# A change to a kernel

A Trainium2 kernel in raw Bass. Each change is traced through the code before it is run; then its result is given, and at the end why.

## The inputs

From the reference program:

~~~python
kernel_name = 'mk_prb_d2_jaxref_r8_fe89d1'
~~~

The reference program's inputs, by name, type and shape:

~~~text
L0_attn_x: float32 [32, 256, 128]
L0_attn_Wq: float32 [128, 128]
L0_attn_bq: float32 [128]
L0_attn_Wk: float32 [128, 128]
L0_attn_bk: float32 [128]
L0_attn_Wv: float32 [128, 128]
L0_attn_bv: float32 [128]
L0_attn_Wo: float32 [128, 128]
L0_attn_bo: float32 [128]
L0_attn_slopes: float32 [16]
L0_ffn_gate_w: float32 [128, 8]
L0_ffn_base_wgu: float32 [128, 704]
L0_ffn_base_wd: float32 [352, 128]
L0_ffn_exp_wgu: float32 [8, 128, 704]
L0_ffn_exp_wd: float32 [8, 352, 128]
L1_attn_Wq: float32 [128, 128]
L1_attn_bq: float32 [128]
L1_attn_Wk: float32 [128, 128]
L1_attn_bk: float32 [128]
L1_attn_Wv: float32 [128, 128]
L1_attn_bv: float32 [128]
L1_attn_Wo: float32 [128, 128]
L1_attn_bo: float32 [128]
L1_ffn_CB: float32 [128, 128]
L1_ffn_SCB: float32 [128]
L1_ffn_bias: float32 [128]
~~~

## The kernel

This version passes the check below.

~~~python
import numpy as np
from contextlib import ExitStack
import concourse.bass as bass
from concourse import mybir
BATCHES, SEQ, HID = 32, 256, 128
HEADS = 16
HEAD_DIM = HID // HEADS
INTER = 352
EXPERTS = 8
MLPS = EXPERTS + 1
QT = SEQ // 128
FT = -(-INTER // 128)
F_ROWS = [min(128, INTER - 128 * f) for f in range(FT)]
UNITS = MLPS * FT
TURNS = BATCHES - 1
EPS = 1e-5
DEPTH = 3
X_SCALE = 16.0
W_SCALE = 64.0
A_SCALE = 16.0
QK_SCALE = 32.0
SIGMA = QK_SCALE * QK_SCALE
GU_SCALE = X_SCALE * W_SCALE
Y_SCALE = A_SCALE * W_SCALE
STRIP = 64
PARTS = 8
MAX_ROW = PARTS * (HEAD_DIM - 1) + 3
FIELDS = (128, 128, EXPERTS, EXPERTS, HEADS, 3, 6)
HANDOVER = 15
def unit_of(w):
    u = (w - HANDOVER) % UNITS
    return u // FT, u % FT
ATTENTION = {
    0: ([], [("pv", 1, 3)], [("stats", 0, 0)]),
    1: ([("aggr", 0, 0), ("norm_ctx", 1, 3)], [("ctx_n", 1, 3), ("norm", 0, 0)], [("strips2", 1, 0)]),
    2: ([("max", 1, 0)], [("ctxT", 1, 0)], [("xn", 0, 0), ("exp", 0, 0)]),
    3: ([("max", 1, 1)], [("out", 1, 0)], [("exp", 0, 1)]),
    4: ([], [("pv", 0, 0)], [("hold", 1, 0), ("xT", 0, 0)]),
    5: ([("max", 1, 2)], [("exp", 0, 2)], [("norm_ctx", 0, 0)]),
    6: ([("ctx_n", 0, 0), ("max", 1, 3)], [("exp", 0, 3)], [("qk", 0, 0)]),
    7: ([], [("pv", 0, 1)], [("split_qk", 0, 0), ("v", 1, 0)]),
    8: ([("max", 1, 4)], [("exp", 0, 4)], [("norm_ctx", 0, 1), ("strips", 0, 0)]),
    9: ([("ctx_n", 0, 1), ("max", 1, 5)], [("exp", 0, 5)], [("router", 0, 0)]),
    10: ([("route", 0, 0)], [("pv", 0, 2), ("route", 0, 1)], [("split_x", 0, 0), ("route", 0, 2)]),
    11: ([("max", 1, 6), ("route", 0, 3)], [("exp", 0, 6), ("e2", 0, 0)], [("norm_ctx", 0, 2)]),
    12: ([("ctx_n", 0, 2), ("max", 1, 7), ("route", 0, 4)], [("exp", 0, 7), ("route", 0, 5)], [("route", 0, 6)]),
    13: ([("maxT", 1, 0)], [("pv", 0, 3), ("route", 0, 7)], [("strips2", 0, 0), ("route", 0, 8)]),
    14: ([("norm_ctx", 0, 3)], [("ctx_n", 0, 3)], []),
    15: ([("max", 0, 0)], [("ctxT", 0, 0)], [("exp", 1, 0)]),
    16: ([("max", 0, 1)], [("exp", 1, 1)], [("v", 0, 0), ("keep_x", 0, 0)]),
    17: ([], [("pv", 1, 0)], []),
    18: ([("max", 0, 2)], [("exp", 1, 2)], [("norm_ctx", 1, 0)]),
    19: ([("ctx_n", 1, 0), ("max", 0, 3)], [("out", 0, 0)], [("exp", 1, 3), ("start", 0, 0), ("load", 0, 0), ("stats", 1, 0)]),
    20: ([("aggr", 1, 0)], [("pv", 1, 1), ("norm", 1, 0)], [("xn", 1, 0)]),
    21: ([("max", 0, 4)], [("exp", 1, 4)], [("norm_ctx", 1, 1), ("ctx_n", 1, 1), ("xT", 1, 0)]),
    22: ([("max", 0, 5)], [("exp", 1, 5)], [("qk", 1, 0)]),
    23: ([], [("pv", 1, 2)], [("split_qk", 1, 0)]),
    24: ([("max", 0, 6)], [("exp", 1, 6)], [("norm_ctx", 1, 2), ("strips", 1, 0)]),
    25: ([("ctx_n", 1, 2), ("max", 0, 7)], [("exp", 1, 7)], [("dense", 1, 0)]),
    26: ([], [], [("maxT", 0, 0)]),
}
def order_of_stages():
    s = []
    for w in range(UNITS):
        before = [(w - k) % UNITS for k in range(4)]
        early, middle, late = ATTENTION[w]
        if unit_of(before[3])[1] == FT - 1:
            s.append(("y_read", 0, before[3]))
        up, gate = ("up", 0, w), ("gate_u", 0, before[1])
        s += [up, gate] if w else [gate, up]
        s += [("tanh", 0, w)] + early + [("gate_g", 0, w), ("high", 0, before[1]), ("low", 0, before[1])]
        s += middle + [("down", 0, before[2])] + late
    return s
STAGES = order_of_stages()
PIPE = ("up", "high", "tanh", "gate_g", "gate_u", "low", "down", "y_read")
def ahead_of_turns():
    keep, window = [], 0
    for s in STAGES:
        kind, l, n = s
        if kind in ("up",):
            window = n
        if kind in PIPE:
            u = (n - HANDOVER) % UNITS
            if n >= HANDOVER and window >= HANDOVER:
                keep.append(s)
        elif kind == "max" and l == 0:
            keep.append(s)
        elif l == 0 and kind in ("maxT", "stats", "aggr", "norm", "xn", "xT", "qk", "split_qk", "router", "route", "e2",
                                 "strips", "strips2", "v", "start", "load", "split_x", "keep_x"):
            keep.append(s)
    return keep
def with_weights(program):
    s, held, used = [], [], (UNITS - HANDOVER) // FT
    for stage in program:
        kind, _, n = stage
        if stage == ("xT", 0, 0):
            s += [("weights", 0, 0), ("slopes", 0, 0), ("slopes", 1, 0)]
        if kind == "up" and unit_of(n)[1] == 0:
            s.append(("weights", 0, unit_of(n)[0] + 1))
        if kind == "max":
            held.append(stage)
            s += [held.pop(0)] if len(held) > 2 else []
        else:
            s += held if kind == "maxT" else []
            s.append(stage)
    return s + [("weights", 0, m) for m in range(used + 1, MLPS)]
AHEAD = ahead_of_turns()
FIRST = with_weights(AHEAD)
FINAL = [s for s in STAGES if s not in AHEAD]
LAST = [s for s in STAGES if s[1] == 1 and s[0] in ("max", "exp", "pv", "norm_ctx", "ctx_n", "ctxT", "out", "hold", "v", "maxT", "strips2")]
END = [("pv", 1, 3), ("norm_ctx", 1, 3), ("ctx_n", 1, 3), ("ctxT", 1, 0), ("out", 1, 0)]
PROGRAMS = {"first": FIRST, "turn": STAGES, "final": FINAL, "last": LAST, "end": END}
MISC = ("xT", "qk", "v", "router", "maxT", "pv", "norm_ctx", "ctxT", "out", "dense")
RANK = {name: {s: n for n, s in enumerate(p)} for name, p in PROGRAMS.items()}
LINKS = {"stats": 1, "aggr": 1, "route": 1, "norm_ctx": 1, "split_x": 1}
class Signal:
    def __init__(self, sem, signals):
        self.sem, self.signals = sem, signals
        self.done, total = {}, {}
        for name, program in PROGRAMS.items():
            count, self.done[name] = 0, {}
            for s in program:
                count += signals(s)
                self.done[name][s] = count
            total[name] = count
        self.per = total["turn"]
        self.prime = self.per - total["first"]
        self.base, self.total = {"first": self.prime}, self.per * (TURNS + 1)
        for name in ("final", "last", "end"):
            self.base[name] = self.total
            self.total += total[name]
    def before(self, turn, here):
        return self.at(turn, here, here, self.signals(here))
    def at(self, turn, here, stage, short=0):
        name = turn if isinstance(turn, str) else "turn"
        rank = RANK[name]
        this = stage in rank and rank[stage] <= rank[here]
        if isinstance(turn, str):
            return self.base[name] + (self.done[name][stage] - short if this else 0)
        return (turn + (1 if this else 0)) * self.per + (self.done[name][stage] - short)
def of(*kinds, layer=None, number=1):
    return lambda s: number if s[0] in kinds and layer in (None, s[1]) else 0
def build(nc, x, w_mlp, w_sq, fields, b_row, k_rows, out):
    f32, f16, u32 = mybir.dt.float32, mybir.dt.float16, mybir.dt.uint32
    ALU, ACT, AX = mybir.AluOpType, mybir.ActivationFunctionType, mybir.AxisListType
    with ExitStack() as ctx:
        def sb(name, shape, dt=f32):
            return ctx.enter_context(nc.sbuf_tensor(name, shape, dt))
        def sem(name):
            return ctx.enter_context(nc.semaphore(name))
        w32 = sb("w32", [128, MLPS, 2 * INTER + FT * 128])
        wgu = sb("wgu", [128, 2, MLPS, 2, INTER], f16)
        wd = sb("wd", [128, 2, MLPS, FT, 128], f16)
        wsq = sb("wsq", [128, 8, 128])
        small = sb("small", [128, sum(FIELDS)])
        starts = [sum(FIELDS[:n]) for n in range(len(FIELDS))]
        ident, cbs, gates, iota, slope_cols, part_mask, bcol = (small[:, s:s + n] for s, n in zip(starts, FIELDS))
        slope32 = slope_cols.rearrange("p (l h) -> p l h", l=2)
        bcols = sb("bcols", [128, 4])
        brow = sb("brow", [128, 4, 128])
        bv_cols = sb("bv_cols", [128, 2, 128])
        slope_rest, slope_row = sb("slope_rest", [128, 2, HEADS // 2]), sb("slope_row", [128, 2, HEADS // 2])
        slope_part = sb("slope_part", [128, 3, 2, HEADS // 2], f16)
        x_in = sb("x_in", [128, QT, HID])
        acc = sb("acc", [128, QT, HID])
        x_mid = sb("x_mid", [128, QT, HID])
        res1 = sb("res1", [128, QT, HID])
        res_hold = sb("res_hold", [128, QT, HID])
        y_out = sb("y_out", [128, QT, HID])
        x16 = [sb("x16_late", [128, 2, SEQ], f16), sb("x16_early", [128, 2, SEQ], f16)]
        both = lambda name, shape, dt=f32: [sb(f"{name}{l}", shape, dt) for l in (0, 1)]
        stats, mv, rstd = both("stats", [128, QT, 6]), both("mv", [128, QT, 2]), both("rstd", [128, QT])
        var = both("var", [128, QT])
        minus_half = sb("minus_half", [128, QT])
        xn, xs = both("xn", [128, QT, HID]), both("xs", [128, SEQ])
        qk32, qk16 = both("qk32", [128, 2, SEQ]), both("qk16", [128, 2, 2, SEQ], f16)
        strips1, strips2 = both("strips1_", [128, 2, HEADS // 2, SEQ], f16), both("strips2_", [128, 2, HEADS // 2, SEQ], f16)
        V = both("V", [128, QT, HEADS, 32])
        row_max, max_t = both("row_max", [128, QT, HEADS]), both("max_t", [HEADS, SEQ], f16)
        ctx_n, ctx_t = both("ctx_n", [128, QT, HID]), both("ctx_t", [128, SEQ])
        prob = sb("prob", [128, 2, QT, 2, 2, SEQ])
        pv_sb = sb("pv_sb", [128, 2, SEQ])
        rden = sb("rden", [128, 2, QT, 4])
        tanh_sb, gated = sb("tanh_sb", [128, FT, SEQ]), sb("gated", [128, FT, SEQ])
        a32 = sb("a32", [128, DEPTH, SEQ])
        a16 = sb("a16", [128, DEPTH, 2, SEQ], f16)
        y_sb = sb("y_sb", [128, QT, HID])
        logit = sb("logit", [128, QT, EXPERTS])
        top = sb("top", [128, QT, 8])
        topi = sb("topi", [128, QT, 8], u32)
        topf = sb("topf", [128, QT, 2])
        gap, e2, den = sb("gap", [128, QT]), sb("e2", [128, QT]), sb("den", [128, QT])
        w12 = sb("w12", [128, QT, 2])
        pick = sb("pick", [128, 2, QT, EXPERTS])
        cw_next = sb("cw_next", [128, QT, EXPERTS])
        cw = sb("cw", [128, QT, EXPERTS])
        ps_max = ctx.enter_context(nc.psum_tensor("ps_max", [128, 2, 2, SEQ], f32))
        ps_exp = ctx.enter_context(nc.psum_tensor("ps_exp", [128, 2, 2, SEQ], f32))
        ps_gu = [ctx.enter_context(nc.psum_tensor(f"ps_gu{n}", [128, 2, SEQ], f32)) for n in (0, 1)]
        ps_y = ctx.enter_context(nc.psum_tensor("ps_y", [128, 512], f32))
        ps_misc = ctx.enter_context(nc.psum_tensor("ps_misc", [128, 512], f32))
        scratch = [nc.dram_tensor(f"scratch{l}", [2, 2, 128, SEQ], f16, kind="Internal").ap() for l in (0, 1)]
        consts_in, x_first, cleared, rows_in = sem("consts_in"), sem("x_first"), sem("cleared"), sem("rows_in")
        weights_in = [sem(f"weights_in{m}") for m in range(MLPS)]
        slopes_ready, slopes_spread = sem("slopes_ready"), sem("slopes_spread")
        bv_spread, bv_out, biases_ready = sem("bv_spread"), sem("bv_out"), sem("biases_ready")
        weights_high, weights_split = sem("weights_high"), sem("weights_split")
        by_stage = []
        def signal(name, *kinds, layer=None, number=1):
            by_stage.append(Signal(sem(name), of(*kinds, layer=layer, number=number)))
            return by_stage[-1]
        misc_full = signal("misc_full", *MISC)
        misc_out = signal("misc_out", "ctx_n", *(k for k in MISC if k != "norm_ctx"))
        max_full = signal("max_full", "max", number=2)
        max_used = signal("max_used", "max", number=2)
        exp_full = signal("exp_full", "exp")
        exp_used = signal("exp_used", "exp")
        gu_full = signal("gu_full", "up")
        tanh_done = signal("tanh_done", "tanh")
        gated_done = signal("gated_done", "gate_g")
        a_done = signal("a_done", "gate_u")
        hi_done = signal("hi_done", "high")
        lo_done = signal("lo_done", "low")
        y_full = Signal(sem("y_full"), lambda s: int(s[0] == "down" and unit_of(s[2])[1] == FT - 1))
        by_stage.append(y_full)
        y_read = signal("y_read", "y_read")
        y_added = signal("y_added", "y_read")
        acc_set = signal("acc_set", "start")
        cw_set = signal("cw_set", "start")
        x_loaded = signal("x_loaded", "load", number=16)
        var_done = signal("var_done", "norm")
        rstd_done = signal("rstd_done", "norm")
        res_set = signal("res_set", "norm", layer=1)
        held = signal("held", "hold")
        normed = signal("normed", "xn")
        x_split = signal("x_split", "split_x")
        x_kept = signal("x_kept", "keep_x")
        qk_high = signal("qk_high", "split_qk")
        qk_low = signal("qk_low", "split_qk")
        qk_written = signal("qk_written", "split_qk", number=16)
        qk_read = [signal(f"qk_read{l}", "strips", layer=l, number=96) for l in (0, 1)]
        copied = [signal(f"copied{l}", "strips2", layer=l, number=16) for l in (0, 1)]
        max_read = [signal(f"max_read{l}", "maxT", layer=l, number=32) for l in (0, 1)]
        gap_ready = Signal(sem("gap_ready"), lambda s: int(s == ("route", 0, 1)))
        by_stage.append(gap_ready)
        e2_ready = signal("e2_ready", "e2")
        stored = signal("stored", "out", layer=1, number=16)
        dve_link = Signal(sem("dve_link"), lambda s: LINKS.get(s[0], 0))
        by_stage.append(dve_link)
        CONSTS = 16 * 3
        def run(engine, stage):
            for s in FIRST:
                stage(*s, "first")
            engine.wait_ge(weights_split, MLPS)
            for g in by_stage:
                engine.wait_ge(g.sem, g.per)
            with engine.Fori(0, TURNS) as i:
                for s in STAGES:
                    stage(*s, i)
            for name in ("final", "last", "end"):
                for g in by_stage:
                    engine.wait_ge(g.sem, g.base[name])
                for s in PROGRAMS[name]:
                    stage(*s, name)
        block = ctx.enter_context(nc.Block())
        @block.sync
        def _(sp):
            for g in by_stage:
                if g.prime:
                    sp.sem_inc(g.sem, g.prime)
            sp.dma_start(small[:, :], fields).then_inc(consts_in, 16)
            sp.dma_start(x_in[:, :, :], x[0]).then_inc(x_first, 16)
            sp.dma_start(brow[:, :, :], b_row).then_inc(consts_in, 16)
            sp.dma_start(wsq[:, :, :], w_sq).then_inc(consts_in, 16)
            for m in (0, 1):
                sp.dma_start(w32[:, m, :], w_mlp[:, m, :]).then_inc(weights_in[m], 16)
            for l in (0, 1):
                for strips in (strips1[l], strips2[l]):
                    sp.dma_start(strips[:, 1, :, :], k_rows).then_inc(rows_in, 16)
            for m in range(2, MLPS):
                sp.dma_start(w32[:, m, :], w_mlp[:, m, :]).then_inc(weights_in[m], 16)
            def number(value):
                return value if isinstance(value, int) else sp.to_reg(value)
            def wait_first(signal, turn, here, stage):
                value = signal.at(turn, here, stage)
                if not isinstance(value, int):
                    value = sp.to_reg(value)
                    sp.wait_ge(cleared, 1)
                sp.wait_ge(signal.sem, value)
            def stage(kind, l, n, turn):
                here = (kind, l, n)
                if kind == "load":
                    wait_first(acc_set, turn, here, ("start", 0, 0))
                    batch = 1 if isinstance(turn, str) else turn + 2
                    sp.dma_start(x_in[:, :, :], x[batch]).then_inc(x_loaded.sem, 16)
                elif kind == "split_qk":
                    sp.wait_ge(qk_low.sem, qk_low.at(turn, here, here))
                    sp.dma_start(scratch[l].rearrange("a s p t -> p a s t"), qk16[l][:, :, :, :]).then_inc(qk_written.sem, 16)
                elif kind == "strips":
                    through = number(max_full.at(turn, here, ("max", l, 7)))
                    written, kept = number(qk_written.at(turn, here, ("split_qk", l, 0))), number(copied[l].at(turn, here, ("strips2", l, 0)))
                    sp.wait_ge(max_full.sem, through)
                    sp.wait_ge(copied[l].sem, kept)
                    sp.wait_ge(qk_written.sem, written)
                    for side, halves in ((0, (0, 0, 1)), (1, (0, 1, 0))):
                        for r, half in enumerate(halves):
                            sp.dma_start(strips1[l][r:128:PARTS, side, :, :],
                                         scratch[l][half, side].rearrange("(g p) t -> p g t", p=16)).then_inc(qk_read[l].sem, 16)
                elif kind == "strips2":
                    through, there = number(exp_full.at(turn, here, ("exp", l, 7))), number(qk_read[l].at(turn, here, ("strips", l, 0)))
                    sp.wait_ge(exp_full.sem, through)
                    sp.wait_ge(qk_read[l].sem, there)
                    sp.dma_start(strips2[l][:, :, :, :], strips1[l][:, :, :, :]).then_inc(copied[l].sem, 16)
                elif kind == "maxT":
                    there, copy = number(misc_out.at(turn, here, here)), number(copied[l].at(turn, here, ("strips2", l, 0)))
                    sp.wait_ge(misc_out.sem, there)
                    sp.wait_ge(copied[l].sem, copy)
                    for j in (0, 1):
                        row = STRIP * j + MAX_ROW
                        sp.dma_start(strips2[l][row:row + 1, 0, :, :], max_t[l][j:HEADS:2, :]).then_inc(max_read[l].sem, 16)
                elif kind == "out" and l == 1:
                    wait_first(misc_out, turn, here, here)
                    batch = {"final": TURNS, "last": TURNS + 1, "end": TURNS + 2}[turn] if isinstance(turn, str) else turn
                    sp.dma_start(out[batch], y_out[:, :, :]).then_inc(stored.sem, 16)
            run(sp, stage)
            sp.wait_ge(stored.sem, stored.total)
            sp.wait_ge(qk_written.sem, qk_written.total)
        @block.gpsimd
        def _(pool):
            nc.gpsimd.memset(minus_half[:, :], -0.5).then_inc(cleared, 1)
            pool.wait_ge(cleared, 1)
            pool.wait_ge(biases_ready, 1)
            pool.wait_ge(x_first, 16)
            def stage(kind, l, n, turn):
                here = (kind, l, n)
                if kind == "low":
                    rows, b = F_ROWS[unit_of(n)[1]], n % DEPTH
                    pool.wait_ge(hi_done.sem, hi_done.at(turn, here, ("high", 0, n)))
                    nc.gpsimd.tensor_tensor(a16[:rows, b, 1, :], a32[:rows, b, :], a16[:rows, b, 0, :],
                                            ALU.subtract).then_inc(lo_done.sem, 1)
                elif kind == "norm":
                    pool.wait_ge(var_done.sem, var_done.at(turn, here, here))
                    nc.gpsimd.tensor_tensor(rstd[l][:, :], var[l][:, :], minus_half[:, :], ALU.pow).then_inc(rstd_done.sem, 1)
                    if l:
                        pool.wait_ge(held.sem, held.at(turn, here, ("hold", 1, 0)))
                        nc.gpsimd.tensor_tensor(res1[:, :, :], x_mid[:, :, :], brow[:, 1:2, :].to_broadcast([128, QT, HID]), ALU.add).then_inc(res_set.sem, 1)
                elif kind == "split_qk":
                    pool.wait_ge(qk_high.sem, qk_high.at(turn, here, here))
                    nc.gpsimd.tensor_tensor(qk16[l][:, 1], qk32[l][:, :, :], qk16[l][:, 0], ALU.subtract).then_inc(qk_low.sem, 1)
                elif kind == "start":
                    pool.wait_ge(misc_out.sem, misc_out.at(turn, here, ("out", 0, 0)))
                    if not isinstance(turn, str):
                        pool.wait_ge(x_loaded.sem, x_loaded.at(turn, here, ("load", 0, 0)))
                    nc.gpsimd.tensor_tensor(acc[:, :, :], x_in[:, :, :], brow[:, 0:1, :].to_broadcast([128, QT, HID]), ALU.add).then_inc(acc_set.sem, 1)
                elif kind == "y_read":
                    pool.wait_ge(y_read.sem, y_read.at(turn, here, here))
                    pool.wait_ge(acc_set.sem, acc_set.at(turn, here, ("start", 0, 0)))
                    pool.wait_ge(y_added.sem, y_added.before(turn, here))
                    nc.gpsimd.tensor_tensor(acc[:, :, :], acc[:, :, :], y_sb[:, :, :], ALU.add).then_inc(y_added.sem, 1)
            run(pool, stage)
        @block.scalar
        def _(act):
            act.wait_ge(biases_ready, 1)
            def stage(kind, l, n, turn):
                here = (kind, l, n)
                if kind == "high":
                    rows, b = F_ROWS[unit_of(n)[1]], n % DEPTH
                    act.wait_ge(a_done.sem, a_done.at(turn, here, ("gate_u", 0, n)))
                    nc.scalar.activation(a16[:rows, b, 0, :], a32[:rows, b, :], ACT.Copy).then_inc(hi_done.sem, 1)
                elif kind == "weights":
                    act.wait_ge(weights_in[n], 16)
                    nc.scalar.activation(wgu[:, 0, n].rearrange("p s f -> p (s f)"), w32[:, n, 0:2 * INTER], ACT.Copy, scale=W_SCALE)
                    nc.scalar.activation(wd[:, 0, n].rearrange("p f n -> p (f n)"), w32[:, n, 2 * INTER:], ACT.Copy,
                                         scale=W_SCALE).then_inc(weights_high, 1)
                elif kind == "tanh":
                    rows = F_ROWS[unit_of(n)[1]]
                    act.wait_ge(gu_full.sem, gu_full.at(turn, here, ("up", 0, n)))
                    nc.scalar.activation(tanh_sb[:rows, n % FT, :], ps_gu[n % 2][:rows, 0, :], ACT.Tanh,
                                         scale=0.5 / GU_SCALE).then_inc(tanh_done.sem, 1)
                elif kind == "y_read":
                    m = unit_of(n)[0]
                    act.wait_ge(y_full.sem, y_full.at(turn, here, ("down", 0, n)))
                    act.wait_ge(y_added.sem, y_added.before(turn, here))
                    if m:
                        act.wait_ge(cw_set.sem, cw_set.at(turn, here, ("start", 0, 0)))
                    for t in range(QT):
                        by = cw[:, t, m - 1:m] if m else 1.0 / Y_SCALE
                        last = nc.scalar.activation(y_sb[:, t, :], ps_y[:, 128 * t:128 * t + 128], ACT.Copy, scale=by)
                    last.then_inc(y_read.sem, 1)
                elif kind == "exp":
                    act.wait_ge(exp_full.sem, exp_full.at(turn, here, here))
                    nc.scalar.activation(prob[:, n // 2 % 2, n % 2], ps_exp[:, :, :, :], ACT.Exp,
                                         scale=1.0 / SIGMA).then_inc(exp_used.sem, 1)
                elif kind in ("xT", "qk", "v", "maxT", "pv", "ctxT"):
                    act.wait_ge(misc_full.sem, misc_full.at(turn, here, here))
                    if kind == "xT":
                        last = nc.scalar.activation(xs[l][:, :], ps_misc[:, 0:SEQ], ACT.Copy, scale=X_SCALE)
                    elif kind == "qk":
                        nc.scalar.activation(qk32[l][:, 0, :], ps_misc[:, 0:SEQ], ACT.Identity, bias=bcols[:, 2 * l:2 * l + 1],
                                             scale=QK_SCALE / X_SCALE / float(np.sqrt(HEAD_DIM)))
                        last = nc.scalar.activation(qk32[l][:, 1, :], ps_misc[:, SEQ:2 * SEQ], ACT.Identity,
                                                    bias=bcols[:, 2 * l + 1:2 * l + 2], scale=QK_SCALE / X_SCALE)
                    elif kind == "v":
                        last = nc.scalar.activation(V[l][:, :, :, 0:HEAD_DIM],
                                                    ps_misc[:, 0:QT * HID].rearrange("p (t h d) -> p t h d", t=QT, d=HEAD_DIM),
                                                    ACT.Copy, scale=1.0 / X_SCALE)
                    elif kind == "maxT":
                        last = nc.scalar.activation(max_t[l][:, :], ps_misc[0:HEADS, 0:SEQ], ACT.Copy, scale=-1.0 / SIGMA)
                    elif kind == "pv":
                        last = nc.scalar.activation(pv_sb[:, n % 2, :], ps_misc[:, 0:SEQ], ACT.Copy)
                    else:
                        last = nc.scalar.activation(ctx_t[l][:, :], ps_misc[:, 0:SEQ], ACT.Copy)
                    last.then_inc(misc_out.sem, 1)
                elif kind == "e2":
                    act.wait_ge(gap_ready.sem, gap_ready.at(turn, here, ("route", 0, 1)))
                    nc.scalar.activation(e2[:, :], gap[:, :], ACT.Exp).then_inc(e2_ready.sem, 1)
            run(act, stage)
        @block.vector
        def _(dve):
            def number(value):
                return value if isinstance(value, int) else dve.to_reg(value)
            def stage(kind, l, n, turn):
                here = (kind, l, n)
                def linked(stage, plain=False):
                    value = number(dve_link.at(turn, here, stage))
                    if plain:
                        dve.wait_ge(consts_in, CONSTS)
                    dve.wait_ge(dve_link.sem, value)
                if kind == "weights":
                    dve.wait_ge(weights_in[n], 16)
                    dve.wait_ge(weights_high, n + 1)
                    for lo, hi, src in ((wgu[:, 1, n].rearrange("p s f -> p (s f)"), wgu[:, 0, n].rearrange("p s f -> p (s f)"), w32[:, n, 0:2 * INTER]),
                                        (wd[:, 1, n].rearrange("p f n -> p (f n)"), wd[:, 0, n].rearrange("p f n -> p (f n)"), w32[:, n, 2 * INTER:])):
                        last = nc.vector.scalar_tensor_tensor(lo, src, W_SCALE, hi, op0=ALU.mult, op1=ALU.subtract)
                    last.then_inc(weights_split, 1)
                elif kind == "slopes":
                    dve.wait_ge(slopes_ready, 1)
                    for strips in (strips1[l], strips2[l]):
                        last = nc.vector.tensor_copy(strips[:, 0, :, :], slope_row[:, l, :].unsqueeze(2).to_broadcast([128, HEADS // 2, SEQ]))
                    last.then_inc(slopes_spread, 1)
                elif kind == "start":
                    dve.wait_ge(y_read.sem, y_read.at(turn, here, ("y_read", 0, HANDOVER - 1)))
                    linked(("route", 0, 8))
                    nc.vector.tensor_copy(cw[:, :, :], cw_next[:, :, :]).then_inc(cw_set.sem, 1)
                elif kind == "stats":
                    src = x_mid if l else x_in
                    if l:
                        dve.wait_ge(misc_out.sem, misc_out.at(turn, here, ("out", 0, 0)))
                    elif isinstance(turn, str):
                        dve.wait_ge(x_first, 16)
                    else:
                        dve.wait_ge(x_loaded.sem, x_loaded.at(turn, here, ("load", 0, 0)))
                    for t in range(QT):
                        last = nc.vector.bn_stats(stats[l][:, t, :], src[:, t, :])
                    last.then_inc(dve_link.sem, 1)
                elif kind == "aggr":
                    linked(("stats", l, 0), plain=True)
                    for t in range(QT):
                        last = nc.vector.bn_aggr(mv[l][:, t, :], stats[l][:, t, :])
                    last.then_inc(dve_link.sem, 1)
                elif kind == "norm":
                    linked(("aggr", l, 0))
                    nc.vector.tensor_scalar(var[l][:, :], mv[l][:, :, 1], EPS, None, ALU.add).then_inc(var_done.sem, 1)
                elif kind == "xn":
                    src = x_mid if l else x_in
                    dve.wait_ge(rstd_done.sem, rstd_done.at(turn, here, ("norm", l, 0)))
                    for t in range(QT):
                        last = nc.vector.tensor_scalar(xn[l][:, t, :], src[:, t, :], mv[l][:, t, 0:1], rstd[l][:, t:t + 1],
                                                       ALU.subtract, ALU.mult)
                    last.then_inc(normed.sem, 1)
                elif kind == "max":
                    a, t = n // 2, n % 2
                    dst = row_max[l][:, t, 4 * a:4 * a + 4].rearrange("p (g j) -> p j g", j=2)
                    for j in (0, 1):
                        dve.wait_ge(max_full.sem, max_full.at(turn, here, here, 1 - j))
                        nc.vector.tensor_reduce(dst[:, j], ps_max[:, j], axis=AX.X, op=ALU.max).then_inc(max_used.sem, 1)
                elif kind == "gate_g":
                    rows = F_ROWS[unit_of(n)[1]]
                    dve.wait_ge(tanh_done.sem, tanh_done.at(turn, here, ("tanh", 0, n)))
                    nc.vector.scalar_tensor_tensor(gated[:rows, n % FT, :], tanh_sb[:rows, n % FT, :], 1.0,
                                                   ps_gu[n % 2][:rows, 0, :], op0=ALU.add, op1=ALU.mult).then_inc(gated_done.sem, 1)
                elif kind == "gate_u":
                    rows = F_ROWS[unit_of(n)[1]]
                    dve.wait_ge(gated_done.sem, gated_done.at(turn, here, ("gate_g", 0, n)))
                    nc.vector.scalar_tensor_tensor(a32[:rows, n % DEPTH, :], gated[:rows, n % FT, :], 0.5 * A_SCALE / GU_SCALE ** 2,
                                                   ps_gu[n % 2][:rows, 1, :], op0=ALU.mult, op1=ALU.mult).then_inc(a_done.sem, 1)
                elif kind == "split_qk":
                    dve.wait_ge(misc_out.sem, misc_out.at(turn, here, ("qk", l, 0)))
                    nc.vector.tensor_copy(qk16[l][:, 0], qk32[l][:, :, :]).then_inc(qk_high.sem, 1)
                elif kind == "split_x":
                    dve.wait_ge(x_kept.sem, x_kept.at(turn, here, ("keep_x", 0, 0)))
                    dve.wait_ge(gu_full.sem, gu_full.at(turn, here, ("up", 0, UNITS - 1)))
                    dve.wait_ge(misc_out.sem, misc_out.at(turn, here, ("xT", 0, 0)))
                    nc.vector.tensor_copy(x16[0][:, 0, :], xs[0][:, :]).then_inc(dve_link.sem, 1)
                    linked(here)
                    nc.vector.tensor_tensor(x16[0][:, 1, :], xs[0][:, :], x16[0][:, 0, :], ALU.subtract).then_inc(x_split.sem, 1)
                elif kind == "keep_x":
                    dve.wait_ge(gu_full.sem, gu_full.at(turn, here, ("up", 0, HANDOVER - 1)))
                    dve.wait_ge(x_split.sem, x_split.at(turn, here, ("split_x", 0, 0)))
                    nc.vector.tensor_copy(x16[1][:, :, :], x16[0][:, :, :]).then_inc(x_kept.sem, 1)
                elif kind == "router":
                    dve.wait_ge(misc_full.sem, misc_full.at(turn, here, here))
                    nc.vector.tensor_scalar(logit[:, :, :], ps_misc[:, 0:QT * EXPERTS].rearrange("p (t e) -> p t e", t=QT),
                                            1.0 / X_SCALE, None, ALU.mult).then_inc(misc_out.sem, 1)
                elif kind == "route":
                    if n:
                        linked(("route", 0, n - 1))
                    if n == 0:
                        value = number(misc_out.at(turn, here, ("router", 0, 0)))
                        dve.wait_ge(consts_in, CONSTS)
                        dve.wait_ge(misc_out.sem, value)
                        for t in range(QT):
                            last = nc.vector.max(top[:, t, :], logit[:, t, :])
                    elif n == 1:
                        nc.vector.tensor_tensor(gap[:, :], top[:, :, 1], top[:, :, 0], ALU.subtract).then_inc(gap_ready.sem, 1)
                        for t in range(QT):
                            last = nc.vector.max_index(topi[:, t, :], top[:, t, :], logit[:, t, :])
                    elif n == 2:
                        last = nc.vector.tensor_copy(topf[:, :, :], topi[:, :, 0:2])
                    elif n == 3:
                        last = nc.vector.tensor_tensor(pick[:, :, :, :], iota[:, :].unsqueeze(1).unsqueeze(1).to_broadcast([128, 2, QT, EXPERTS]),
                                                       topf[:, :, :].rearrange("p t c -> p c t").unsqueeze(3).to_broadcast([128, 2, QT, EXPERTS]),
                                                       ALU.is_equal)
                    elif n == 4:
                        dve.wait_ge(e2_ready.sem, e2_ready.at(turn, here, ("e2", 0, 0)))
                        last = nc.vector.tensor_scalar(den[:, :], e2[:, :], 1.0, Y_SCALE, ALU.add, ALU.mult)
                    elif n == 5:
                        last = nc.vector.reciprocal(w12[:, :, 0], den[:, :])
                    elif n == 6:
                        last = nc.vector.tensor_tensor(w12[:, :, 1], e2[:, :], w12[:, :, 0], ALU.mult)
                    elif n == 7:
                        last = nc.vector.tensor_tensor(pick[:, :, :, :], pick[:, :, :, :],
                                                       w12[:, :, :].rearrange("p t c -> p c t").unsqueeze(3).to_broadcast([128, 2, QT, EXPERTS]),
                                                       ALU.mult)
                    else:
                        last = nc.vector.tensor_tensor(cw_next[:, :, :], pick[:, 0], pick[:, 1], ALU.add)
                    last.then_inc(dve_link.sem, 1)
                elif kind == "norm_ctx":
                    dve.wait_ge(misc_full.sem, misc_full.at(turn, here, here))
                    src = ps_misc[:, 0:QT * 128].rearrange("p (t h d) -> p t h d", t=QT, d=32)
                    nc.vector.reciprocal(rden[:, n % 2], src[:, :, :, HEAD_DIM]).then_inc(dve_link.sem, 1)
                elif kind == "ctx_n":
                    linked(("norm_ctx", l, n))
                    src = ps_misc[:, 0:QT * 128].rearrange("p (t h d) -> p t h d", t=QT, d=32)
                    dst = ctx_n[l][:, :, 32 * n:32 * n + 32].rearrange("p t (h d) -> p t h d", d=HEAD_DIM)
                    nc.vector.tensor_tensor(dst, src[:, :, :, 0:HEAD_DIM], rden[:, n % 2].unsqueeze(3).to_broadcast([128, QT, 4, HEAD_DIM]),
                                            ALU.mult).then_inc(misc_out.sem, 1)
                elif kind == "hold":
                    dve.wait_ge(misc_out.sem, misc_out.at(turn, here, ("out", 1, 0)))
                    nc.vector.tensor_copy(res_hold[:, :, :], res1[:, :, :]).then_inc(held.sem, 1)
                elif kind in ("out", "dense"):
                    dve.wait_ge(misc_full.sem, misc_full.at(turn, here, here))
                    src = ps_misc[:, 0:QT * HID].rearrange("p (t d) -> p t d", t=QT)
                    if kind == "dense":
                        dve.wait_ge(res_set.sem, res_set.at(turn, here, ("norm", 1, 0)))
                        last = nc.vector.tensor_tensor(res1[:, :, :], src, res1[:, :, :], ALU.add)
                    elif l == 0:
                        dve.wait_ge(y_added.sem, y_added.at(turn, here, ("y_read", 0, HANDOVER - 1)))
                        last = nc.vector.tensor_tensor(x_mid[:, :, :], src, acc[:, :, :], ALU.add)
                    else:
                        dve.wait_ge(held.sem, held.at(turn, here, ("hold", 1, 0)))
                        dve.wait_ge(stored.sem, stored.before(turn, here))
                        last = nc.vector.tensor_tensor(y_out[:, :, :], src, res_hold[:, :, :], ALU.add)
                    last.then_inc(misc_out.sem, 1)
            chain = sem("setup_chain")
            done = [0]
            def then(ins):
                done[0] += 1
                ins.then_inc(chain, 1)
                dve.wait_ge(chain, done[0])
            for tile in (res1[:, :, :], res_hold[:, :, :], ctx_n[1][:, :, :], xs[1][:, :]):
                nc.vector.memset(tile, 0.0)
            nc.vector.memset(prob[:, :, :, :, :, :], 1.0)
            for l in (0, 1):
                last = nc.vector.memset(V[l][:, :, :, :], 0.0)
            then(last)
            for l in (0, 1):
                last = nc.vector.memset(V[l][:, :, :, HEAD_DIM:HEAD_DIM + 1], 1.0)
            dve.wait_ge(consts_in, CONSTS)
            for l in (0, 1):
                last = nc.vector.tensor_copy(bv_cols[:, l, :], bcol[:, 4 + l:5 + l].to_broadcast([128, 128]))
            last.then_inc(bv_spread, 1)
            then(nc.vector.tensor_scalar(slope32[:, :, :], slope32[:, :, :], SIGMA, None, ALU.mult))
            then(nc.vector.tensor_copy(slope_part[:, 0], slope32[:, :, :]))
            then(nc.vector.tensor_tensor(slope_rest[:, :, :], slope32[:, :, :], slope_part[:, 0], ALU.subtract))
            then(nc.vector.tensor_copy(slope_part[:, 1], slope_rest[:, :, :]))
            then(nc.vector.tensor_tensor(slope_part[:, 2], slope_rest[:, :, :], slope_part[:, 1], ALU.subtract))
            then(nc.vector.tensor_scalar(slope_row[:, :, :], slope_part[:, 0], part_mask[:, 0:1], None, ALU.mult))
            for r in (1, 2):
                last = nc.vector.scalar_tensor_tensor(slope_row[:, :, :], slope_part[:, r], part_mask[:, r:r + 1], slope_row[:, :, :],
                                                      op0=ALU.mult, op1=ALU.add)
                if r == 1:
                    then(last)
            last.then_inc(slopes_ready, 1)
            for l in (0, 1):
                nc.vector.tensor_scalar(bcols[:, 2 * l:2 * l + 1], bcol[:, 2 * l:2 * l + 1], QK_SCALE / float(np.sqrt(HEAD_DIM)), None, ALU.mult)
                nc.vector.tensor_scalar(bcols[:, 2 * l + 1:2 * l + 2], bcol[:, 2 * l + 1:2 * l + 2], QK_SCALE, None, ALU.mult)
            then(nc.vector.tensor_tensor(brow[:, 1], brow[:, 1], brow[:, 3], ALU.add))
            then(nc.vector.tensor_scalar(brow[:, 2, :], brow[:, 2, :], 1.0 / 127.0, 1.0 / X_SCALE, ALU.mult, ALU.mult))
            nc.vector.tensor_tensor(cbs[:, :], cbs[:, :], brow[:, 2, :], ALU.mult)
            dve.wait_ge(bv_out, 1)
            for l in (0, 1):
                last = nc.vector.tensor_tensor(brow[:, l, :], ps_misc[:, 128 * l:128 * l + 128], brow[:, l, :], ALU.add)
            last.then_inc(biases_ready, 1)
            run(dve, stage)
        @block.tensor
        def _(pe):
            def stage(kind, l, n, turn):
                here = (kind, l, n)
                if kind == "up":
                    m, f = unit_of(n)
                    rows = F_ROWS[f]
                    before = n - 2 if n >= 2 else UNITS - 1 - n
                    pe.wait_ge(a_done.sem, a_done.at(turn, here, ("gate_u", 0, before)))
                    if isinstance(turn, str) and turn == "first":
                        pe.wait_ge(weights_split, m + 1)
                    if n == HANDOVER:
                        pe.wait_ge(x_split.sem, x_split.at(turn, here, ("split_x", 0, 0)))
                    if n == 0:
                        pe.wait_ge(x_kept.sem, x_kept.at(turn, here, ("keep_x", 0, 0)))
                    for side in (0, 1):
                        cols = slice(128 * f, 128 * f + rows)
                        for k, (w_half, x_half) in enumerate(((0, 0), (0, 1), (1, 0))):
                            last = nc.tensor.matmul(ps_gu[n % 2][:rows, side, :], wgu[:, w_half, m, side, cols], x16[n < HANDOVER][:, x_half, :],
                                                    start=(k == 0), stop=(k == 2))
                    last.then_inc(gu_full.sem, 1)
                elif kind == "down":
                    m, f = unit_of(n)
                    rows = F_ROWS[f]
                    pe.wait_ge(lo_done.sem, lo_done.at(turn, here, ("low", 0, n)))
                    if f == 0:
                        pe.wait_ge(y_read.sem, y_read.at(turn, here, ("y_read", 0, (n - 1) % UNITS)))
                    for t in range(QT):
                        for k, (a_half, w_half) in enumerate(((0, 0), (0, 1), (1, 0))):
                            last = nc.tensor.matmul(ps_y[:, 128 * t:128 * t + 128], a16[:rows, n % DEPTH, a_half, 128 * t:128 * t + 128],
                                                    wd[:rows, w_half, m, f, :], start=(f == 0 and t == 0 and k == 0),
                                                    stop=(f == FT - 1 and k == 2), skip_group_check=True)
                    if f == FT - 1:
                        last.then_inc(y_full.sem, 1)
                elif kind in ("max", "exp"):
                    if kind == "max":
                        full, used, bank, src, one, other, rows = max_full, max_used, ps_max, strips1[l], 0, 1, MAX_ROW
                        if n == 0 and isinstance(turn, str) and turn == "first":
                            pe.wait_ge(slopes_spread, 2)
                        if n == 0:
                            pe.wait_ge(qk_read[l].sem, qk_read[l].at(turn, here, ("strips", l, 0)))
                    else:
                        full, used, bank, src, one, other, rows = exp_full, exp_used, ps_exp, strips2[l], 1, 0, MAX_ROW + 1
                        if n == 0:
                            pe.wait_ge(max_read[l].sem, max_read[l].at(turn, here, ("maxT", l, 0)))
                    a, t = n // 2, n % 2
                    for j in (0, 1):
                        if kind == "max" or j == 0:
                            pe.wait_ge(used.sem, used.before(turn, here) - (kind == "max" and j == 0))
                        for g in (0, 1):
                            strip = slice(STRIP * j, STRIP * j + rows)
                            last = nc.tensor.matmul(bank[:, j, g, :], src[strip, one, 2 * a + g, 128 * t:128 * t + 128],
                                                    src[strip, other, 2 * a + g, :], start=True, stop=True)
                        if kind == "max" or j == 1:
                            last.then_inc(full.sem, 1)
                elif kind in MISC:
                    pe.wait_ge(misc_out.sem, misc_out.before(turn, here))
                    if kind == "xT":
                        pe.wait_ge(normed.sem, normed.at(turn, here, ("xn", l, 0)))
                        for t in range(QT):
                            last = nc.tensor.transpose(ps_misc[:, 128 * t:128 * t + 128], xn[l][:, t, :], ident[:, :])
                    elif kind == "qk":
                        for side in (0, 1):
                            last = nc.tensor.matmul(ps_misc[:, SEQ * side:SEQ * (side + 1)], wsq[:, 4 * l + side, :], xs[l][:, :],
                                                    start=True, stop=True)
                    elif kind in ("v", "dense"):
                        for t in range(QT):
                            last = nc.tensor.matmul(ps_misc[:, 128 * t:128 * t + 128], xs[l][:, 128 * t:128 * t + 128],
                                                    wsq[:, 4 * l + 2, :] if kind == "v" else cbs[:, :], start=True, stop=True)
                    elif kind == "router":
                        for t in range(QT):
                            last = nc.tensor.matmul(ps_misc[:, EXPERTS * t:EXPERTS * (t + 1)], xs[l][:, 128 * t:128 * t + 128], gates[:, :],
                                                    start=True, stop=True)
                    elif kind == "maxT":
                        pe.wait_ge(max_used.sem, max_used.at(turn, here, ("max", l, 7)))
                        for t in range(QT):
                            last = nc.tensor.transpose(ps_misc[0:HEADS, 128 * t:128 * t + 128], row_max[l][:, t, :], ident[:, :])
                    elif kind == "pv":
                        pe.wait_ge(exp_used.sem, exp_used.at(turn, here, ("exp", l, 2 * n + 1)))
                        for t in range(QT):
                            for c in range(4):
                                last = nc.tensor.matmul(ps_misc[32 * c:32 * c + 32, 0:SEQ], V[l][:, t, 4 * n + c, :],
                                                        prob[:, n % 2, t, c % 2, c // 2, :], start=(t == 0), stop=(t == QT - 1))
                    elif kind == "norm_ctx":
                        for t in range(QT):
                            last = nc.tensor.transpose(ps_misc[:, 128 * t:128 * t + 128], pv_sb[:, n % 2, 128 * t:128 * t + 128], ident[:, :])
                    elif kind == "ctxT":
                        for t in range(QT):
                            last = nc.tensor.transpose(ps_misc[:, 128 * t:128 * t + 128], ctx_n[l][:, t, :], ident[:, :])
                    elif kind == "out":
                        for t in range(QT):
                            last = nc.tensor.matmul(ps_misc[:, 128 * t:128 * t + 128], ctx_t[l][:, 128 * t:128 * t + 128],
                                                    wsq[:, 4 * l + 3, :], start=True, stop=True)
                    last.then_inc(misc_full.sem, 1)
            pe.wait_ge(consts_in, CONSTS)
            pe.wait_ge(bv_spread, 1)
            for l in (0, 1):
                last = nc.tensor.matmul(ps_misc[:, 128 * l:128 * l + 128], bv_cols[:, l, :], wsq[:, 4 * l + 3, :], start=True, stop=True)
            last.then_inc(bv_out, 1)
            pe.wait_ge(biases_ready, 1)
            pe.wait_ge(rows_in, 64)
            run(pe, stage)
def kernel(**inputs):
    import concourse.bacc as bacc
    from concourse.bass_utils import run_bass_kernel_spmd
    a = {k: np.asarray(v) for k, v in inputs.items()}
    c = np.ascontiguousarray
    x = a["L0_attn_x"].reshape(BATCHES, QT, 128, HID).transpose(0, 2, 1, 3)
    x = np.concatenate([x, np.zeros((1,) + x.shape[1:], x.dtype)])
    w_gu = np.concatenate([a["L0_ffn_base_wgu"][None], a["L0_ffn_exp_wgu"]]).transpose(1, 0, 2)
    w_d = np.concatenate([a["L0_ffn_base_wd"][None], a["L0_ffn_exp_wd"]])
    w_d = np.pad(w_d, ((0, 0), (0, FT * 128 - INTER), (0, 0))).reshape(MLPS, FT, 128, HID).transpose(2, 0, 1, 3).reshape(128, MLPS, -1)
    w_sq = np.stack([a[f"L{l}_attn_W{n}"].T for l in (0, 1) for n in "qkvo"], 1)
    b_col = np.stack([a["L0_attn_bq"], a["L0_attn_bk"], a["L1_attn_bq"], a["L1_attn_bk"], a["L0_attn_bv"], a["L1_attn_bv"]], 1)
    rows = np.stack([a["L0_attn_bo"], a["L1_attn_bo"], a["L1_ffn_SCB"], a["L1_ffn_bias"]])
    b_row = np.broadcast_to(rows[None], (128, 4, 128))
    slopes1 = -np.power(np.float32(2.0), np.linspace(-4.0, -0.3, HEADS, dtype=np.float32)).astype(np.float32)
    both = np.stack([a["L0_attn_slopes"], slopes1])
    slopes, parts = np.zeros((128, 2, HEADS // 2), np.float32), np.zeros((128, 3), np.float32)
    k_rows = np.zeros((128, HEADS // 2, SEQ), np.float16)
    for j in (0, 1):
        for r in range(3):
            slopes[STRIP * j + PARTS * r + 3] = both[:, j::2]
            parts[STRIP * j + PARTS * r + 3, r] = 1
            k_rows[STRIP * j + PARTS * r + 3] = np.arange(SEQ)
        k_rows[STRIP * j + MAX_ROW] = SIGMA
    numbers = np.broadcast_to(np.arange(EXPERTS, dtype=np.float32), (128, EXPERTS))
    fields = [np.eye(128, dtype=np.float32), a["L1_ffn_CB"].T, a["L0_ffn_gate_w"], numbers, slopes.reshape(128, HEADS), parts, b_col]
    arrays = {
        "x": c(x), "w_mlp": c(np.concatenate([w_gu, w_d], 2)), "w_sq": c(w_sq), "fields": c(np.concatenate(fields, 1)),
        "b_row": c(b_row), "k_rows": k_rows,
    }
    nc = bacc.Bacc("TRN2", target_bir_lowering=False, num_devices=1)
    aps = [nc.dram_tensor(k, v.shape, mybir.dt.from_np(v.dtype), kind="ExternalInput").ap() for k, v in arrays.items()]
    out = nc.dram_tensor("out", (TURNS + 3, 128, QT, HID), mybir.dt.float32, kind="ExternalOutput").ap()
    build(nc, *aps, out)
    r = run_bass_kernel_spmd(nc, [arrays], core_ids=[0])
    return r.results[0]["out"][2:].transpose(0, 2, 1, 3).reshape(BATCHES, SEQ, HID)
~~~

## The check

Each version is built for the chip and then run in the instruction-level simulator with its race detector on. The run must end, and the outputs must be finite and agree with the reference within bounds. A version can fail by a data race, a semaphore race, a deadlock, NaN or inf, wrong values, a read of memory that it has not written, or a refusal by the build. The simulator fills memory that was never written with NaN and refuses most reads of bytes that still belong to an earlier tile.

## Change 1, to the kernel above

~~~diff
--- before.py
+++ after.py
@@ -99,16 +99,31 @@
             s.append(("weights", 0, unit_of(n)[0] + 1))
         if kind == "max":
             held.append(stage)
-            s += [held.pop(0)] if len(held) > 2 else []
+            s += [held.pop(0)] if len(held) > 4 else []
         else:
             s += held if kind == "maxT" else []
             s.append(stage)
     return s + [("weights", 0, m) for m in range(used + 1, MLPS)]
 AHEAD = ahead_of_turns()
 FIRST = with_weights(AHEAD)
-FINAL = [s for s in STAGES if s not in AHEAD]
-LAST = [s for s in STAGES if s[1] == 1 and s[0] in ("max", "exp", "pv", "norm_ctx", "ctx_n", "ctxT", "out", "hold", "v", "maxT", "strips2")]
-END = [("pv", 1, 3), ("norm_ctx", 1, 3), ("ctx_n", 1, 3), ("ctxT", 1, 0), ("out", 1, 0)]
+def merged(one, two):
+    s, one, two = [], list(one), list(two)
+    while one and two:
+        s += [one.pop(0), two.pop(0)]
+    return s + one + two
+def behind_the_loop():
+    turn = [s for s in STAGES if s not in AHEAD]
+    cut = turn.index(("out", 0, 0)) + 1
+    attends = [s for s in turn[cut:] if s[0] in ("exp", "pv", "norm_ctx", "ctx_n")]
+    prepares = [s for s in turn[cut:] if s not in attends]
+    pass_2 = [s for s in STAGES if s[1] == 1 and s[0] in ("exp", "pv", "norm_ctx", "ctx_n") and s[2] < 3 or s[:2] == ("exp", 1)]
+    close = [("pv", 1, 3), ("norm_ctx", 1, 3), ("ctx_n", 1, 3), ("ctxT", 1, 0), ("out", 1, 0)]
+    beside = len(prepares) // 2
+    final = turn[:cut] + merged(prepares, attends[:beside])
+    left = attends[beside:] + close + [("hold", 1, 0), ("v", 1, 0), ("strips2", 1, 0)]
+    last = merged([("max", 1, n) for n in range(8)], left) + [("maxT", 1, 0)]
+    return final, last, pass_2 + close
+FINAL, LAST, END = behind_the_loop()
 PROGRAMS = {"first": FIRST, "turn": STAGES, "final": FINAL, "last": LAST, "end": END}
 MISC = ("xT", "qk", "v", "router", "maxT", "pv", "norm_ctx", "ctxT", "out", "dense")
 RANK = {name: {s: n for n, s in enumerate(p)} for name, p in PROGRAMS.items()}
@@ -125,19 +140,23 @@
             total[name] = count
         self.per = total["turn"]
         self.prime = self.per - total["first"]
-        self.base, self.total = {"first": self.prime}, self.per * (TURNS + 1)
+        self.start, self.total = {"first": self.prime, "turn": self.per * TURNS}, self.per * (TURNS + 1)
         for name in ("final", "last", "end"):
-            self.base[name] = self.total
+            self.start[name] = self.total
             self.total += total[name]
     def before(self, turn, here):
         return self.at(turn, here, here, self.signals(here))
     def at(self, turn, here, stage, short=0):
-        name = turn if isinstance(turn, str) else "turn"
-        rank = RANK[name]
-        this = stage in rank and rank[stage] <= rank[here]
-        if isinstance(turn, str):
-            return self.base[name] + (self.done[name][stage] - short if this else 0)
-        return (turn + (1 if this else 0)) * self.per + (self.done[name][stage] - short)
+        if not isinstance(turn, str):
+            this = RANK["turn"][stage] <= RANK["turn"][here]
+            return (turn + (1 if this else 0)) * self.per + (self.done["turn"][stage] - short)
+        if RANK[turn].get(stage, len(STAGES)) <= RANK[turn][here]:
+            return self.start[turn] + self.done[turn][stage] - short
+        earlier = list(PROGRAMS)[:list(PROGRAMS).index(turn)]
+        for name in reversed(earlier):
+            if stage in RANK[name]:
+                return self.start[name] + self.done[name][stage] - short
+        return self.prime
 def of(*kinds, layer=None, number=1):
     return lambda s: number if s[0] in kinds and layer in (None, s[1]) else 0
 def build(nc, x, w_mlp, w_sq, fields, b_row, k_rows, out):
@@ -258,8 +277,6 @@
                 for s in STAGES:
                     stage(*s, i)
             for name in ("final", "last", "end"):
-                for g in by_stage:
-                    engine.wait_ge(g.sem, g.base[name])
                 for s in PROGRAMS[name]:
                     stage(*s, name)
         block = ctx.enter_context(nc.Block())
~~~

### Trace

1. The diff, hunk by hunk.
   - `with_weights`: the held list of layer-0 "max" stages in FIRST goes from 2 to 4 deep. It touches `ps_max`, `max_full`, `max_used` in FIRST only.
   - `merged`, `behind_the_loop`: new FINAL, LAST and END orders.
   - `Signal.start` replaces `base`. `at` for string turns now looks up the last earlier program holding the stage, with "turn" counted at TURNS.
   - `run`: the full waits on every `by_stage` semaphore before final, last and end are removed.

2. Held depth. Every engine runs FIRST in the same order, so counts follow it. A "max" may be delayed by up to four max positions. "maxT" flushes all held before itself: `s += held if kind == "maxT" else []`. `held` is not cleared, but maxT of layer 0 occurs at window 26, after which no max follows. Maxes wait on `qk_read` at n == 0 only, and "strips" precedes them. "strips2" waits on `exp_full` and `qk_read`, not on max. "strips" in the next program waits for `max_full` at ("max",0,7). This closes.

3. What does FINAL contain? STAGES minus AHEAD. AHEAD holds layer-0 maxes, maxT, stats through keep_x and start/load, and the pipe for n >= 15. The pipe stages left are those of n < 15, and those of n >= 15 met in windows 0..14, where `window` is below HANDOVER (high, low, down of 24..26, gate_u of 26). Layer 0 left: exp, pv, norm_ctx, ctx_n, ctxT, out, hold. Layer 1: everything. ("out",0,0) is at window 19. Are pipe stages left after that? y_read of n=14 falls in window 17, down 14 in window 16; but "up" for w>=15 sets window>=15, and kept needs `n >= HANDOVER`, so n=14 tails remain in FINAL before window 19. All pipe is before the cut.

4. After the cut (window 19 late onwards): ("exp",1,3), (start and load are AHEAD), ("stats",1,0); w20 aggr, pv 1 1, norm, xn; w21 exp 4, norm_ctx 1, ctx_n 1, xT; w22 exp 5, qk; w23 pv 2, split_qk; w24 exp 6, norm_ctx 2, strips; w25 ctx_n 2, exp 7, dense. Early stages of layer 1 in windows 0..14 (pv 3, norm_ctx 3, ctx_n 3, ctxT, out, hold, v, max 1 0..7, maxT, strips2) precede the cut.
   attends = exp3, pv1, exp4, norm_ctx1, ctx_n1, exp5, pv2, exp6, norm_ctx2, ctx_n2, exp7 (11). prepares = stats, aggr, norm, xn, xT, qk, split_qk, strips, dense (9). `beside` = 4.
   final tail: stats, exp3, aggr, pv1, norm, exp4, xn, norm_ctx1, xT, qk, split_qk, strips, dense. left = ctx_n1, exp5, pv2, exp6, norm_ctx2, ctx_n2, exp7, then close, hold, v, strips2.

5. Question: xT now sits between norm_ctx1 and ctx_n1, both using `ps_misc`. norm_ctx is PE transposes into `ps_misc`; vector writes `rden`, and ctx_n reads `ps_misc` later. `misc_out` counts "ctx_n" and every MISC kind except norm_ctx. In final, norm_ctx1 raises `misc_full` but not `misc_out`. Then xT on PE runs `pe.wait_ge(misc_out.sem, misc_out.before(turn, here))`. `before` equals the cumulative count of prior misc_out signals; ctx_n1 is in LAST, so it is not counted. PE's xT therefore does not wait for ctx_n1 and overwrites `ps_misc` after norm_ctx1. ctx_n1 in LAST would then read dense's data in `ps_misc`.

6. Is the order really norm_ctx1, then xT? merged pairs prepares with attends[:4] = exp3, pv1, exp4, norm_ctx1. Recheck the list with window order: w19 late "exp 1 3"; w20 middle pv 1 1; w21 middle exp 4; w21 late norm_ctx 1, ctx_n 1. So index 3 is norm_ctx1 and index 4 is ctx_n1. But does the cut's slice hold anything else? Within w19: early ctx_n 1 0, max; middle out 0 0; high and low are earlier in the window; then down; late exp 1 3, start, load, stats. Index of ("out",0,0) precedes ("down",0,17): n=17 is AHEAD. In w20: tanh 20, aggr, gate_g, high, low, pv, norm, down, xn: pipe parts are AHEAD, and y_read stages of n >= 15 as well. Are there y_read or down entries with n < 15? before[3] of w >= 20 is at least 17. None.
   prepares also includes any max of layer 0? These are AHEAD. maxT 0 is AHEAD. So prepares has 9: stats, aggr, norm, xn, xT, qk, split_qk, strips, dense. 9 // 2 = 4. The split stands.

7. Consequence in order. PE in final: norm_ctx1 transposes fill `ps_misc` columns 0..255, `misc_full`+1. Vector's norm_ctx1 reciprocal reads `ps_misc` and signals `dve_link`, which PE never waits on. PE's xT needs `normed` at xn, and vector runs xn before norm_ctx1 (order xn, norm_ctx1). So xn done does not imply the reciprocal done. PE's xT transposes write the `ps_misc` bank while the vector reciprocal may be reading: `misc_out` before xT is met once pv1 is out. The write of xT and the read of `rden` source are unordered, and on the same bank the Trainium skill's PSUM page says such an overlap is a collision.

8. Does any other wait on PE sit between? Final's removed `g.base` waits were at program boundaries, not here. PE's xT: `misc_out.before`, then `normed.at`. Scalar's xT waits `misc_full`. No line orders reciprocal before xT's write. A race detector following semaphores reports this pair irrespective of timing. Later ctx_n1 would read `ps_misc` after dense, with values of the wrong product: context heads 4..7 for layer 1 wrong in the batch.

9. Counter-check of later effects. LAST: max 0, ctx_n1, max 1, exp5 and so on. ctx_n1's `linked(("norm_ctx",1,1))` looks back to final and is met; no hang. pv2 waits `misc_out.before`, which includes ctx_n1. In `close` hold and out: out 1 0 waits `held.at` ("hold",1,0), found in final; fine. Nothing blocks the run before step 7's place.

10. Other places. `at` with `pass_2` in END: stages exp 0..7, pv 0..2, norm_ctx, ctx_n, then close; END's exp 0 needs `max_read` of LAST's maxT, and `strips2` in LAST waits for `exp_full` of exp7 before it. LAST order puts strips2 after close and max 7 before maxT; consistent. LAST's `max` uses `qk_read` from final's strips. The removed boundary waits also bore DMA semaphores such as `stored`; `stored.before` still orders `y_out`. These do not come earlier than step 7.

11. Forecast. The split between norm_ctx 1 and ctx_n 1 leaves xT's write to `ps_misc` unordered with the vector's `reciprocal` read. That is found on every schedule by a detector that follows semaphores, before the finite wrong values that ctx_n 1 would produce. If the reciprocal happened to be judged ordered, xT or dense against ctx_n would give wrong values. A data race is the first failure expected.

Verdict before the run: it fails with a data race (chance of passing: 4 in 100).

### Result

The version failed with a data race.

~~~text
PsumBankConflict: PSUM bank conflict (core 0): DVE READ(ps_misc) and the earlier PE WRITE(ps_misc) both use PSUM bank 7, partitions 0-31, and nothing orders them: the earlier instruction is PE instruction #17896 and engine DVE is only synchronized with PE instructions through #17894.
Prior Instruction I-4063 :  PE Matmult out=[dt.float32@ps_misc_set+128:[[512, 128], [1, 128]]] in=[dt.float32@small_set:[[297, 128], [1, 128]], dt.float32@xn1_set+128:[[256, 128], [1, 128]]] start_tensor_calc=True stop_tensor_calc=True is_transpose=True tile_size=(128, 128) tile_position=(0, 0)  update:S[misc_full]++1
Current Instruction I-2257 : DVE Reciprocal wait:S[misc_full]>=980 out=[dt.float32@rden_set+8:[[16, 128], [1, 8]]] in=[dt.float32@ps_misc_set+8:[[512, 128], [32, 8]]]  update:S[dve_link]++1
~~~

## Trying a fix

Steps 5 to 7 found this. I-4063 (#17896) is the second `xT` transpose, from `xn1` to `ps_misc`+128. I-2257, `norm_ctx` 1's reciprocal, knows PE only through #17894 at `misc_full`>=980. The repair must keep other `MISC` stages out of the pair; `beside` = 4 admits `xT`.

~~~diff
--- before.py
+++ after.py
@@ -119,5 +119,5 @@
     pass_2 = [s for s in STAGES if s[1] == 1 and s[0] in ("exp", "pv", "norm_ctx", "ctx_n") and s[2] < 3 or s[:2] == ("exp", 1)]
     close = [("pv", 1, 3), ("norm_ctx", 1, 3), ("ctx_n", 1, 3), ("ctxT", 1, 0), ("out", 1, 0)]
-    beside = len(prepares) // 2
+    beside = attends.index(("norm_ctx", 1, 1))
     final = turn[:cut] + merged(prepares, attends[:beside])
     left = attends[beside:] + close + [("hold", 1, 0), ("v", 1, 0), ("strips2", 1, 0)]
@@ -343,4 +343,5 @@
             sp.wait_ge(stored.sem, stored.total)
             sp.wait_ge(qk_written.sem, qk_written.total)
+            sp.wait_ge(x_loaded.sem, x_loaded.total)
         @block.gpsimd
         def _(pool):
~~~

`beside` becomes 3, so `norm_ctx` 1 and `ctx_n` 1 both open `left`, and only a `max` stage, which uses `ps_max`, falls between them. `pv_sb` slot 1 survives until then. The added wait covers the last `x_in` load, which the removed boundary waits covered; its total is reached by the loop's own loads. The remaining risk is an ordering that those boundary waits carried, though `at` names the last earlier occurrence of each stage. Chance of passing: 88 in 100.

The patched version passed the check.

The run bears out the cause, and the patch cures the fault; it was not run on a chip. It gives up `norm_ctx` 1 beside the preparing stages in FINAL: the stage moves to LAST. The `x_loaded` wait is an addition that this fault did not need, and no run tested it alone. "the loop's own loads" is wrong: its total of 512 counts 31 loads of the loop and one of FIRST.

## Why change 1 failed

`misc_out` is raised by "ctx_n", not by "norm_ctx", so the next stage's `misc_out.before` protects `ps_misc` only if ctx_n precedes it in the program. Before the change FINAL kept the order of `STAGES`, which holds to that.

The rule comes from the code's counting plus the message. A chip could go wrong too (not run): by the Trainium skill's PSUM page, colliding reads mostly return wrong data, and ctx_n 1 would read dense's product anyway.

The trace in hindsight. The forecast was right, with the right cause. Steps 4 to 7 decided it.

Step 3 is false in two places, neither of which matters to the verdict. "high, low, down of 24..26": before the cut, the leftovers with n >= 15 are gate_u, high and low of 26 only, down 25 and 26, and y_read 26. "Layer 0 left: ... hold": hold exists only as ("hold", 1, 0). Step 7's "`dve_link`, which PE never waits on" is also too broad: `run` has every engine wait once on each `by_stage` semaphore before the loop, `dve_link` included, but no such wait stands between norm_ctx 1 and xT, so its conclusion holds. Step 9's "In `close` hold and out" misplaces hold, which follows `close` in LAST; the `held` wait is met from FINAL all the same.

The second fault named, ctx_n 1 reading dense's data, is absent from the patched version, where no other `MISC` stage falls between the two. No run tests the deeper held list by itself, but the patched version keeps it and passes.

To carry over. When a schedule list is cut or interleaved, check that a stage which raises no release signal stays with the stage that raises it for the shared PSUM bank, with no other user of that bank between them.
